# A change to a kernel

A Trainium2 kernel in raw Bass. Each change is traced through the code before it is run; then its result is given, and at the end why.

## The inputs

From the reference program:

~~~python
kernel_name = 'mk_decoder_postln_d2_seqx_r8_2d2056'
~~~

The reference program's inputs, by name, type and shape:

~~~text
x: float32 [2, 512, 128]
ctx_768: float32 [2, 77, 96]
mask_BxS_bf1: bool [2, 512]
mask_BxS2_bf1: bool [2, 77]
L0_attn_w_attn: float32 [128, 384]
L0_attn_w_proj: float32 [128, 128]
L0_xattn_Wq: float32 [128, 128]
L0_xattn_Wk: float32 [96, 128]
L0_xattn_Wv: float32 [96, 128]
L0_xattn_W_film_in: float32 [128, 256]
L0_xattn_b_film_in: float32 [256]
L0_xattn_W_film_out: float32 [128, 256]
L0_xattn_b_film_out: float32 [256]
L0_xattn_g_norm_in: float32 [128]
L0_xattn_b_norm_in: float32 [128]
L0_xattn_g_norm_out: float32 [128]
L0_xattn_b_norm_out: float32 [128]
L0_xattn_g_ffn: float32 [128]
L0_xattn_b_ffn: float32 [128]
L0_xattn_W1: float32 [128, 512]
L0_xattn_b1: float32 [512]
L0_xattn_W2: float32 [512, 128]
L0_xattn_b2: float32 [128]
L0_xattn_log_dt: float32 [128]
L0_xattn_A_re: float32 [128, 64]
L0_xattn_A_im: float32 [128, 64]
L0_xattn_C_re: float32 [128, 64]
L0_xattn_C_im: float32 [128, 64]
L0_xattn_D_skip: float32 [128]
L0_xattn_mod_gate: float32 []
L0_ffn_sim_matrix: float32 [128, 16]
L0_ffn_gates: float32 [16]
L0_ffn_q_proj: float32 [16, 128, 64]
L0_ffn_k_proj: float32 [16, 128, 64]
L0_ffn_v_proj: float32 [16, 128, 64]
L0_ffn_o_proj: float32 [16, 64, 128]
L1_attn_Wq: float32 [64, 128]
L1_attn_Wk: float32 [64, 128]
L1_attn_Wv: float32 [64, 128]
L1_attn_Qc: float32 [8, 64, 64]
L1_attn_Vc: float32 [8, 64, 128]
L1_attn_Wa_w: float32 [512, 128]
L1_attn_Wa_b: float32 [512]
L1_attn_Wo: float32 [128, 1024]
L1_attn_gamma: float32 [128]
L1_attn_beta: float32 [128]
L1_xattn_Wq: float32 [128, 128]
L1_xattn_bq: float32 [128]
L1_xattn_Wk: float32 [96, 128]
L1_xattn_bk: float32 [128]
L1_xattn_Wv: float32 [96, 128]
L1_xattn_bv: float32 [128]
L1_xattn_Wo: float32 [128, 128]
L1_xattn_bo: float32 [128]
L1_ffn_Wg: float32 [128, 16]
L1_ffn_W1: float32 [16, 128, 256]
L1_ffn_b1: float32 [16, 256]
L1_ffn_W11: float32 [16, 128, 256]
L1_ffn_b11: float32 [16, 256]
L1_ffn_W2: float32 [16, 256, 128]
L1_ffn_b2: float32 [16, 128]
L1_ffn_Ws1: float32 [128, 512]
L1_ffn_bs1: float32 [512]
L1_ffn_Ws11: float32 [128, 512]
L1_ffn_bs11: float32 [512]
L1_ffn_Ws2: float32 [512, 128]
L1_ffn_bs2: float32 [128]
~~~

## The kernel

This version passes the check below. Parts that the changes do not touch are left out, as marked.

~~~python
from contextlib import ExitStack
import numpy as np
import concourse.bass as bass
from concourse import mybir
F32 = mybir.dt.float32
BF16 = mybir.dt.bfloat16
U8 = mybir.dt.uint8
U32 = mybir.dt.uint32
ALU = mybir.AluOpType
ACT = mybir.ActivationFunctionType
AX = mybir.AxisListType
P = 128
B, T, C = 2, 512, 128
NT = B * T // P
HT = NT // B
# ... lines 16 to 44 left out
        self.ps, self.filled, self.drained, self.use = ps, filled, drained, use
# ... lines 46 to 54 left out
        self.core, self.uses = core, [0] * BANKS
# ... lines 56 to 66 left out
        self.banks = ctx.enter_context(nc.psum_tensor("banks", [P, BANKS, 512], F32))
        self.bank = [self.banks[:, k] for k in range(BANKS)]
        self.filled = [self.sem(f"bank{k}_filled") for k in range(BANKS)]
        self.drained = [self.sem(f"bank{k}_drained") for k in range(BANKS)]
        self.ring = Ring(self)
# ... lines 72 to 85 left out
    def tile(self, name, shape, dt=F32, ctx=None):
        return (ctx or self.ctx).enter_context(self.nc.sbuf_tensor(name, shape, dt))
    def resident(self, name, shape, dt=F32, ctx=None):
# ... lines 89 to 104 left out
        self.core, self.at, self.end = core, at, end
    def __call__(self, name, shape, dt=F32):
# ... lines 107 to 111 left out
    def resident(self, name, shape, dt=F32):
        self.core.tiles[name] = self(name, shape, dt)
# ... lines 114 to 116 left out
        self.core = core
# ... lines 118 to 127 left out
        self.core = core
# ... lines 129 to 137 left out
    def dve(self, dve, step, src, dst, eps=1e-5, ready=None):
# ... lines 139 to 162 left out
    def act(self, act, step):
        k = self.on_act % 2
        self.on_act += 1
        act.wait_ge(self.variance_ready, self.on_act)
        step(act.activation(self.log[:, k], self.var[:, k], ACT.Ln))
        act.activation(self.root[:, k], self.log[:, k], ACT.Exp, scale=-0.5).then_inc(self.root_ready, 1)
# ... lines 169 to 173 left out
def load_all(core, x):
    io = core.io
    plan = [("lin", "ident", None, F32, None)]
    plan += [("x", x[:, HT * b:HT * b + HT], io["x"][b].rearrange("(i p) c -> p i c", p=P)) for b in range(B)]
    plan += [("lin", n, None, F32, None) for n in ("w_attn", "head_of", "causal", "lin_w_proj")]
# ... lines 179 to 192 left out
    core.ident16, core.bias16 = (core.tile(n, [P, P], BF16) for n in ("ident16", "bias16"))
    core.size = core.tile("x_size", [P, NT + NE])
    core.gates = core.nc.dram_tensor("ea_gates", [NE, B, T], F32, kind="Internal").ap()
    core.rounded, core.w_split = core.sem("ea_operands_rounded"), core.sem("ea_weights_split")
    named = [p for p in plan if p[0] != "x"]
    for group, name, shape, dt, _ in named:
        if name in KEPT:
            core.resident(name, shape or list(io[name].shape), dt)
    core.experts_at = core.room("experts_room", EXPERTS_ROOM, core.experts)
    core.first_at = core.room("first_room", FIRST_ROOM, core.early)
    core.first = Region(core, core.first_at, core.first_at + FIRST_ROOM)
    for group, name, shape, dt, _ in named:
# ... lines 205 to 207 left out
    core.first.resident("near", [P, P, LB])
    plan = send(core, [p if p[0] == "x" else (p[0], whole(core.tiles[p[1]]), io[p[1]] if p[4] is None else p[4])
                for p in plan])
    core.to_load_first = [p for p in plan if p[0] == "ssk"]
    core.to_load = [p for p in plan if p[0] != "ssk"]
def load_waves(core, waves, experts):
    io = core.io
    core.waves_to_load = send(core, [("kernel_dft", whole(waves.resident(n, [P, LT, T])), io[n].rearrange("(l p) f -> p l f", p=P))
                for n in ("cos_lag", "sin_lag")])
    experts.resident("w_qkv", list(io["w_qkv"].shape))
    experts.resident("w_o", [P, NE // 2, P])
    core.experts_to_load = send(core, [("ea", whole(core.tiles["w_qkv"]), io["w_qkv"]),
                ("ea", whole(core.tiles["w_o"]), io["w_o"].rearrange("(j e) d c -> (e d) j c", e=2))])
def whole(tile):
    return tile[tuple(slice(None) for _ in tile.shape)]
def late(core, plan, group, name, shape=None, dt=F32, src=None):
# ... lines 224 to 227 left out
    io, plan = core.io, []
# ... lines 229 to 236 left out
    io, plan = core.io, []
# ... lines 238 to 241 left out
    core.slots = core.nc.dram_tensor("em_slots", [SLOTS * P, ROW], F32, kind="Internal").ap()
    core.results = core.nc.dram_tensor("em_results", [(2 * NT + SLOTS) * P, P], F32, kind="Internal").ap()
    core.pool_dma = [core.sem(f"em_pool_dma{n}_landed") for n in range(NT)]
# ... lines 245 to 254 left out
    for group, _, _ in plan:
        counts[group] = counts.get(group, 0) + 16
    for group, n in counts.items():
        core.loaded[group] = (core.sem(f"{group}_loaded"), n)
    return plan
def linear_attention(core, sb, kernel, x, out):
    H, D = 16, C // 16
    STRIPS, SH = 4, 4
# ... lines 263 to 269 left out
    xT = sb("lin_xT", [P, HT, P])
# ... lines 271 to 277 left out
    strip_head = sb("lin_strip_head", [P, SH])
    same_head = sb("lin_same_head", [P, 2, P])
    exp_of = sb("lin_exp_of", [P, 2, 512])
    relu_of = sb("lin_relu_of", [P, 2, 512])
    q_strip = sb("lin_q_strip", [P, 2, SH, P])
    scores = sb("lin_scores", [P, 2, STRIPS, SH, P])
    state = sb("lin_state", [P, 2, 2, P])
    den = sb("lin_den", [P, 2, P])
    yT = sb("lin_yT", [P, 2, P])
    features = []
    for b in range(B):
        lo, hi = HT * b, HT * b + HT
        features += [(f"q{b}", qT[:, lo:hi], P), (f"k{b}", kT[:, lo:hi], P),
                     (f"ks{b}0", k_rows[:, lo:lo + 2], None), (f"ks{b}1", k_rows[:, lo + 2:hi], None)]
    def order():
        out = [("features", 0), ("score", 0), ("features", 1)]
# ... lines 294 to 304 stand in the diff
    scored = core.banks[:, 0:STRIPS, :].rearrange("p r (j t) -> p r j t", j=SH)
    pads_ready = sem("pads_ready")
    elu_exp = sem("elu_exp")
    k_rows_relu = sem("k_rows_relu")
    elu_done = [sem(f"elu{b}_done") for b in range(B)]
    v_ready = sem("v_ready")
    heads_ready = sem("heads_ready")
    strip_ready = sem("strip_ready")
    scores_ready, scores_masked = sem("scores_ready"), sem("scores_masked")
    summed = sem("summed")
    state_ready = sem("state_ready")
    out_ready = sem("out_ready")
    def strip(r):
        return slice(SW * r, SW * r + SW)
    def half(b):
        return slice(HT * b, HT * b + HT)
# ... lines 321 to 324 left out
    def tensor(pe):
        core.wait_loaded(pe, "x", "lin")
# ... lines 327 to 344 left out
        def score(g):
# ... lines 346 to 352 left out
        def gather(g):
# ... lines 354 to 376 left out
            for side in range(2):
                for j in range(SH):
                    for r in range(STRIPS):
                        w = one_pad[:, strip(j)] if side else v_pad[:, g, r, strip(j)]
                        ins = pe.matmul(s.ps[strip(r), side * P:(side + 1) * P], w, scores[:, g % 2, r, j],
# ... lines 382 to 384 left out
        def project(g):
# ... lines 386 to 389 left out
        return {"features": project_features, "score": score, "gather": gather, "project": project}
    def scalar(act):
        def features_of(b):
# ... lines 393 to 397 left out
            for n in range(4 * b, 4 * b + 4):
                name, _, _ = features[n]
# ... lines 400 to 420 left out
        return {"features": features_of}
    def gpsimd(pool, step):
# ... lines 423 to 430 left out
        def features_of(b):
            for n in range(4 * b, 4 * b + 4):
                name, dst, _ = features[n]
# ... lines 434 to 451 left out
        return {"pads": pads, "strips": strips, "features": features_of}
    def vector(dve, step):
        def heads():
            core.wait_loaded(dve, "x", "lin")
# ... lines 456 to 461 left out
        def features_of(b):
            for n in range(4 * b, 4 * b + 4):
                name, dst, _ = features[n]
# ... lines 465 to 474 left out
        def mask(g):
# ... lines 476 to 478 left out
            dve.tensor_tensor(scores[:, g % 2].rearrange("p r j t -> p (r j) t"),
# ... lines 480 to 488 left out
                              same_head[:, :, :].rearrange("p a c -> p (a c)"), ALU.mult
                              ).then_inc(state_ready, 1)
        def divide(g):
            s = ring[f"y{g}"]
            s.ready(dve)
            step(dve.reciprocal(den[:, g % 2], s.ps[:, P:2 * P]))
            if g >= 2:
                ring[f"o{g - 2}"].ready(dve)
            dve.tensor_tensor(yT[:, g % 2], s.ps[:, 0:P], den[:, g % 2], ALU.mult).then_inc(s.drained, 1)
        def add(g):
            s = ring[f"o{g}"]
            s.ready(dve)
            dve.tensor_tensor(out[:, g], s.ps[:, 0:P], x[:, g], ALU.add).then_inc(s.drained, 1)
            if g % HT == HT - 1:
                s.taken(dve)
        def norm(b):
# ... lines 505 to 513 stand in the diff
K_TOP = 32
class StateSpaceKernel:
    def __init__(self, core, region):
        def sb(name, shape, dt=F32):
            return region("ssk_" + name, shape, dt)
        def sem(name):
            return core.sem("ssk_" + name)
        self.core, self.t = core, core.tiles
        self.wave = [sb(f"near_wave{n}", [P, P, LB]) for n in range(2)]
        self.angle = sb("far_angle", [P, P, LA])
        self.dt = sb("dt", [P, P])
        self.zr = sb("zr", [P, P])
        self.turn = sb("turn", [P, P])
        self.small = [sb(f"small{n}", [P, P]) for n in range(10)]
        self.round = sb("round", [P, 1])
        self.far = self.t["far"]
        self.near = self.t["near"]
# ... lines 531 to 540 left out
        self.near_done, self.far_done = core.sem("near_done"), core.sem("far_done")
        self.taps_out, self.taps_in = core.sem("taps_out"), core.sem("taps_in")
    def half(self, n):
        return slice(n * P // 2, (n + 1) * P // 2)
# ... lines 545 to 567 left out
    def near_turns(self, act, n):
        act.wait_ge(self.turn_ready, 1)
        for b in range(LB):
            act.activation(self.wave[n][:, :, b], self.turn[:, :], ACT.Identity, scale=float(b),
                           bias=self.t["ssk_phase"][:, 1 + n:2 + n]).then_inc(self.angles, 1)
    def far_turns(self, act):
        for a in range(LA):
            act.activation(self.angle[:, :, a], self.turn[:, :], ACT.Identity, scale=float(LB * a),
                           bias=self.t["ssk_phase"][:, 0:1]).then_inc(self.angles, 1)
    def wholes(self, act, which, n):
        act.wait_ge(self.round_ready, 1)
        act.wait_ge(self.angles, LB * (n + 1) if which == "near" else 2 * LB + LA)
# ... lines 580 to 592 left out
    def near_sizes_of(self, act):
        act.wait_ge(self.z_ready, 1)
        for b in range(LB):
            act.activation(self.near[:, :, b], self.zr[:, :], ACT.Exp, scale=float(b)).then_inc(self.sizes, 1)
    def far_sizes_of(self, act, lags):
        act.wait_ge(self.fractions, self.turn_of("far", 1))
        for a in lags:
            act.activation(self.far[:, :, a], self.zr[:, :], ACT.Exp, scale=float(LB * a)
# ... lines 601 to 630 left out
    def sizes_inverted(self, dve, step):
        are, aim = (self.t["modes"][:, n] for n in (0, 1))
        re, im = (self.small[n][:, :] for n in (6, 7))
        step(dve.tensor_tensor(re, are, are, ALU.mult))
        step(dve.tensor_tensor(im, aim, aim, ALU.mult))
        step(dve.tensor_tensor(re, re, im, ALU.add))
        step(dve.reciprocal(re, re))
    def weights(self, dve, step):
        are, aim = (self.t["modes"][:, n] for n in (0, 1))
        em, cm, re, nr, ni, q = (self.small[n][:, :] for n in (4, 5, 6, 8, 9, 1))
        step(dve.tensor_tensor(cm, nr, are, ALU.mult))
        step(dve.tensor_tensor(q, ni, aim, ALU.mult))
        step(dve.tensor_tensor(cm, cm, q, ALU.add))
        dve.scalar_tensor_tensor(cm, cm, 2.0, re, ALU.mult, ALU.mult).then_inc(self.weights_ready, 1)
        step(dve.tensor_tensor(em, ni, are, ALU.mult))
        step(dve.tensor_tensor(q, nr, aim, ALU.mult))
# ... lines 647 to 654 stand in the diff
            for n, weight in enumerate((self.small[5], self.small[4])):
                w = self.wave[n][:, d]
                step.mark(pool.tensor_tensor(w, w, spread(weight[:, d], 2, shape), ALU.mult))
        step.wait()
        for d in parts:
            w = [x[:, d] for x in self.wave]
            step.mark(pool.tensor_tensor(w[0], w[0], w[1], ALU.add))
        step.wait()
        pool.wait_ge(self.sizes, LB)
        for d in parts:
            pool.tensor_tensor(self.near[:, d], self.wave[0][:, d], self.near[:, d], ALU.mult).then_inc(self.near_done, 1)
# ... lines 666 to 678 stand in the diff
                                self.near[:, 32 * j + d], start=True, stop=True, skip_group_check=True)
        ins.then_inc(slot.filled, 1)
    def turn_lags(self, sp, slot, lags):
        slot.taken(sp)
        for j in range(4):
            sp.dma_start(self.scratch[:, 32 * j:32 * j + 32].rearrange("(a b) d -> a b d", b=LB),
                         lags[32 * j:32 * j + 32]).then_inc(self.taps_out, 16)
        sp.wait_ge(self.taps_out, 64)
# ... lines 687 to 693 stand in the diff
    sb, late = core.first, core.tail
    def sem(name):
        return core.sem("xa_" + name)
    ident = t["ident"]
    rows = {n: t["rows"][:, a:b] for n, (a, b) in core.rows.items()}
    bias = {n: t["cols"][:, a:b] for n, (a, b) in core.cols.items()}
    xT = sb("xa_xT", [P, HT, P])
    qT = sb("xa_qT", [P, HT, P])
    k_wide = sb("xa_k_wide", [P, B, H, G])
    v = sb("xa_v", [G, B, P])
    mask_row = sb("xa_mask_row", [1, B, G])
    text_weight = sb("xa_text_weight", [P, NT])
    ones = sb("xa_ones", [1, P])
    score = sb("xa_score", [P, 2, H, G])
    left = sb("xa_left", [P, 2, H, G])
    top = sb("xa_top", [P, 2, 4, H, 8])
    prob = sb("xa_prob", [P, 2, H, G])
    total = sb("xa_total", [P, 2, H])
    mean = sb("xa_mean", [P, NT, G])
    u = sb("xa_u", [P, NT, P])
    film_const = sb("xa_film_const", [P, 2, 2, P])
    norm_cols = sb("xa_norm_cols", [P, 2])
    b1 = sb("xa_b1_moved", [P, 4])
    for name in ("taps", "kernel_re", "kernel_im"):
        late.resident(name, [P, LT, P])
    meanT = late("xa_meanT", [G, NT, P])
    cT = late("xa_cT", [P, NT, P])
    film = late("xa_film", [P, NT, 4, P])
    part = [late(f"xa_part{n}", [P, LT, P]) for n in range(4)]
    yr, yi = part[0], part[2]
    xt = late("xa_xt", [P, NT, P])
    lags = late("xa_lags", [P, LB, HD2])
    h = late("xa_h", [P, NT, P])
    hT = late("xa_hT", [P, NT, P])
# ... lines 728 to 736 stand in the diff
    order = [("mean", 0), ("film", 0), ("forth", 0), ("back", 0), ("mean", 1), ("film", 1), ("up", 0), ("forth", 1),
             ("down", 0), ("back", 1), ("up", 1), ("down", 1)]
    plan = ["taps", "norm_cols", "b1", "kernel_re", "kernel_im"]
    for stage, b in order[:2]:
        plan += work[b][stage]
    ring.update(core.ring.plan(plan, (6, 7)))
    ring.update(core.ring.plan([n for stage, b in order[2:] for n in work[b][stage]], (3, 4, 5, 6, 0, 1, 2, 7)))
    consts_ready, ones_ready = sem("consts_ready"), sem("ones_ready")
    selected, shifted = sem("selected"), sem("shifted")
    exps = sem("exps")
    mean_ready = sem("mean_ready")
    weighed, total_ready = sem("weighed"), sem("total_ready")
    w1_ready = sem("w1_ready")
    carried_ready = sem("carried_ready")
    unit_ready, normed = sem("unit_ready"), sem("normed")
    u_ready = sem("u_ready")
# ... lines 753 to 758 left out
    def half(b):
        return slice(HT * b, HT * b + HT)
# ... lines 761 to 764 left out
    def sync(sp):
        core.kernel.turn_lags(sp, ring["taps"], lags)
    def tensor(pe):
        def consts():
            core.wait_loaded(pe, "xa")
            s = ring["keys"]
# ... lines 771 to 773 left out
            s = ring["values"]
# ... lines 775 to 780 left out
            s = ring["consts"]
            s.claim(pe)
            pe.matmul(s.ps[:, :], ones[:, :], t["film_bias"][:, :], start=True, stop=True).then_inc(s.filled, 1)
        def queries(b):
            pe.wait_ge(x_ready, HT * (b + 1))
# ... lines 786 to 794 left out
        def score(g):
            ring[f"q{g // HT}"].taken(pe)
            if g == 0:
                ring["keys"].taken(pe)
                pe.wait_ge(consts_ready, 2)
# ... lines 800 to 818 left out
        def kernel_of():
            core.wait_loaded(pe, "kernel_dft")
            pe.wait_ge(core.kernel.taps_in, 16)
# ... lines 822 to 836 left out
        def film_of(b):
            ring["values"].taken(pe)
# ... lines 839 to 895 left out
        return {"consts": consts, "queries": queries, "score": score, "taps": lambda: core.kernel.multiply(pe, ring["taps"]),
                "columns": columns_of, "kernel": kernel_of, "mean": mean_of, "film": film_of, "forth": forth,
                "back": back, "up": up_of, "down": down, "busy": lambda: keep_busy(pe, x, 8)}
    def scalar(act, step):
# ... lines 900 to 903 left out
        def values():
            move("values", v[:, :, :], lambda s: s.ps[0:G, 0:B * P])
        def queries(b):
            move(f"xT{b}", xT[:, :])
            move(f"q{b}", qT[:, :])
        def scores(g):
            if g >= 2:
                act.wait_ge(shifted, g - 1)
            move(f"s{g}", score[:, g % 2], lambda s: s.ps[:, 0:H * G].rearrange("p (h g) -> p h g", h=H))
        def exp(g):
# ... lines 914 to 928 left out
        def taps():
            move("taps", lags[:, :, :], lambda s: s.ps[:, :].rearrange("p (d b) -> p b d", b=LB))
# ... lines 931 to 946 left out
        return {"values": values, "queries": queries, "scores": scores, "exp": exp, "context": context, "turned": turned, "gelu": gelu,
                "taps": taps, "columns": columns_of, "kernel": kernel_of, "round": round_experts}
    def gpsimd(pool, step):
        def affine(b):
# ... lines 951 to 954 left out
        def shift(g):
# ... lines 956 to 959 left out
            pool.tensor_tensor(prob[:, k], score[:, k], spread(top[:, k, 0, :, 0], 2, [P, H, G]),
# ... lines 961 to 991 left out
        def move_bias(b):
            pool.wait_ge(x_ready, HT * (b + 1))
# ... lines 994 to 999 left out
        return {"affine": affine, "shift": shift, "weigh": weigh, "average": average, "scale": scale, "skip": skip, "bias": move_bias,
                "add_bias": add_bias, "split": split_experts}
    def vector(dve, step):
        def norm_in(b):
            dve.wait_ge(x_ready, HT * (b + 1))
            core.norm.dve(dve, step, x[:, half(b)], u[:, half(b)], ready=unit_ready)
        def select(g):
            k = g % 2
            ring[f"s{g}"].taken(dve)
            for r in range(K_TOP // 8):
                src = left if r else score
# ... lines 1011 to 1078 left out
        def norm_ff(b):
            core.norm.dve(dve, step, xt[:, half(b)], h[:, half(b)], ready=h_ready)
        def finish(b):
# ... lines 1082 to 1087 left out
            s.taken(dve)
            core.norm.dve(dve, step, xt[:, hb], xt[:, hb])
            step.wait()
            step(dve.tensor_tensor(xt[:, hb], xt[:, hb], spread(rows["g_out"], 1, [P, HT, P]), ALU.mult))
            dve.wait_ge(x_bias_ready, b + 1)
            step(dve.tensor_tensor(xt[:, hb], xt[:, hb], x_bias[:, hb], ALU.add))
            core.norm.dve(dve, step, xt[:, hb], out[:, hb])
            if b < B - 1:
                var, root = core.norm.last()
                step(dve.tensor_tensor(core.size[:, hb], var, root, ALU.mult))
                step.mark(dve.scalar_tensor_tensor(core.size[:, hb], core.size[:, hb], float(C), root, ALU.mult,
                                                   ALU.mult))
        def setup():
            core.wait_loaded(dve, "xa")
            s = ring["keys"]
            s.ready(dve)
# ... lines 1104 to 1110 stand in the diff
            step(dve.tensor_copy(text_weight[:, :], t["mask_text"][:, :]))
            step.mark(dve.tensor_scalar(text_weight[:, :], text_weight[:, :], 1.0 / H, None, ALU.mult))
            step.mark(dve.memset(total[:, :, :], 0.0))
            s = ring["consts"]
            s.ready(dve)
            const = s.ps[:, :].rearrange("p (o k c) -> p o k c", o=2, k=2)
            step.mark(dve.tensor_scalar(film_const[:, :, 0], const[:, :, 0], rows["mod_gate"], 1.0, ALU.mult,
                                        ALU.add))
            dve.tensor_scalar(film_const[:, :, 1], const[:, :, 1], rows["mod_gate"], None, ALU.mult
                              ).then_inc(s.drained, 1)
            s.taken(dve)
            step.wait()
        def move_b1():
            s = ring["b1"]
            s.ready(dve)
            dve.tensor_tensor(b1[:, :], s.ps[:, 0:4], bias["xa_b1"], ALU.add).then_inc(s.drained, 1)
        def begin():
            dve.memset(ones[:, :], 1.0).then_inc(ones_ready, 1)
        return {"begin": begin, "setup": setup, "norm_in": norm_in, "select": select, "invert": invert, "b1": move_b1,
                "film": film_of, "scale": scale, "multiply": multiply, "combine": combine, "modulate": modulate,
                "norm_ff": norm_ff, "finish": finish}
    return {"sync": sync, "tensor": tensor, "scalar": scalar, "gpsimd": gpsimd, "vector": vector}
def first_layers(core, x, mid, out):
    nc = core.nc
    lin_at = core.first.end - LIN_ROOM
    core.tail = Region(core, lin_at, core.first.end)
    experts = Region(core, core.experts_at, core.experts_at + EXPERTS_ROOM)
    kernel = core.kernel = StateSpaceKernel(core, experts)
    waves = Region(core, core.experts_at, core.experts_at + 2 * LT * T * 4)
    load_waves(core, waves, Region(core, waves.end, waves.end + 2 * LT * T * 4))
# ... lines 1141 to 1165 stand in the diff
            two["taps"]()
            two["columns"]()
            two["queries"](1)
            two["score"](4)
            two["kernel"]()
            two["score"](5)
            two["mean"](0)
            two["film"](0)
            two["score"](6)
            two["score"](7)
            two["forth"](0)
            two["back"](0)
            two["mean"](1)
            two["film"](1)
            two["up"](0)
            two["forth"](1)
            two["down"](0)
            two["back"](1)
            two["up"](1)
            two["down"](1)
            two["busy"]()
        @block.scalar
        def _(act):
            step = core.steps(act, "act")
            one, two = lin["scalar"](act), ssm["scalar"](act, step)
            kernel.issue_loads(act)
            load_exp_and_log(act)
            kernel.rates(act)
            kernel.small_waves(act)
            one["features"](0)
            one["features"](1)
# ... lines 1197 to 1202 stand in the diff
            kernel.near_sizes_of(act)
            kernel.load_waves(act)
            for which in ("near", "far"):
                for n in range(2):
# ... lines 1207 to 1229 stand in the diff
            two["exp"](4)
            two["scores"](6)
            two["exp"](5)
            two["scores"](7)
            two["exp"](6)
            two["round"]()
            two["exp"](7)
            core.norm.act(act, step)
            two["context"](1)
            two["turned"](0)
            two["gelu"](0)
            load_exp_and_log(act)
            core.norm.act(act, step)
            two["turned"](1)
            core.norm.act(act, step)
            two["gelu"](1)
            load_exp_and_log(act)
            for _ in range(2 * B - 1):
                core.norm.act(act, step)
            core.keep("act", step)
        @block.gpsimd
        def _(pool):
            step = core.steps(pool, "pool")
            one, two = lin["gpsimd"](pool, step), ssm["gpsimd"](pool, step)
            kernel.constants(pool)
            one["pads"]()
            for g in range(NT):
                one["strips"](g)
                if g == 1:
# ... lines 1259 to 1269 stand in the diff
                if g + 1 < NT and g + 1 != HT:
                    two["shift"](g + 1)
                two["average"](g)
                if g + 1 == HT:
                    two["shift"](HT)
                elif g == HT:
                    two["skip"](0)
            two["skip"](1)
            for b in range(B):
                two["bias"](b)
            two["add_bias"](0)
            for n in range(3):
                two["split"](n)
            two["add_bias"](1)
            core.keep("pool", step)
        @block.vector
        def _(dve):
            step = core.steps(dve, "dve")
            one, two = lin["vector"](dve, step), ssm["vector"](dve, step)
            kernel.turns(dve, step)
# ... lines 1290 to 1297 stand in the diff
                    one["mask"](g + 1)
                if g == 0:
                    kernel.sizes_inverted(dve, step)
# ... lines 1301 to 1306 stand in the diff
                    kernel.fraction(dve, "far", g - 4)
                if g:
                    one["add"](g - 1)
# ... lines 1310 to 1322 stand in the diff
            two["invert"](3)
            two["select"](4)
            two["norm_in"](1)
            two["film"](0)
            two["select"](5)
            two["invert"](4)
            two["select"](6)
            two["invert"](5)
            two["multiply"](0)
            two["combine"](0)
            two["select"](7)
            two["invert"](6)
            two["invert"](7)
            two["modulate"](0)
            two["norm_ff"](0)
            two["film"](1)
# ... lines 1339 to 1347 left out
NE, HD = 16, 64
def expert_attention(core, x, out):
    nc = core.nc
    t = core.tiles
    with ExitStack() as ctx:
        def sb(name, shape, dt=F32):
# ... lines 1354 to 1359 left out
        xT = sb("xT", [P, NT, P])
# ... lines 1361 to 1395 left out
        ring = core.ring.plan(["xT0", "size", "xT1", "logit"], range(4, BANKS))
        ring.update(core.ring.plan([f"unit{g}_{j}" for g in range(NT) for j in range(PAIRS)], range(4)))
        plan = []
# ... lines 1399 to 1403 left out
        ring.update(core.ring.plan(plan, (4, 5, 6)))
        ring.update(core.ring.plan(["gateT0", "gateT1", "out0"], (7,)))
        ring.update(core.ring.plan(["out1"], (3,)))
# ... lines 1407 to 1414 left out
        def half(b):
            return slice(HT * b, HT * b + HT)
        keep_busy = KeepBusy(core, 4)
        with nc.Block() as block:
            @block.sync
            def _(sp):
# ... lines 1421 to 1425 left out
                for b in range(B):
                    for n in range(2):
                        one = core.gates[n:NE:2, b, :]
                        sp.dma_start(wide[HD * n:HD * n + HD, :, b, :], one.partition_broadcast(HD)
                                     ).then_inc(gates_spread, 16)
            @block.tensor
            def _(pe):
# ... lines 1433 to 1454 left out
                def project(g, j):
# ... lines 1456 to 1473 left out
                def score(g):
# ... lines 1475 to 1507 left out
                for g in range(NT):
                    if g % HT == 0:
                        ring[f"xT{g // HT}"].taken(pe)
                    project(g, 0)
                    if g >= 3:
                        attend(g - 3)
                    project(g, 1)
                    project(g, 2)
                    if g >= 2:
                        score(g - 2)
                    for j in (3, 4, 5):
                        project(g, j)
                    if g >= 2:
                        turn_prob(g - 2)
                    project(g, 6)
                    if g >= 1:
                        turn_rows(g - 1)
                    project(g, 7)
# ... lines 1526 to 1538 left out
                score(NT - 2)
# ... lines 1540 to 1545 left out
                score(NT - 1)
# ... lines 1547 to 1554 left out
            def _(act):
# ... lines 1556 to 1626 left out
                for b in range(B):
                    core.norm.act(act, step)
# ... lines 1629 to 1647 left out
            def _(dve):
# ... lines 1649 to 1653 left out
                var, root = core.norm.last()
# ... lines 1655 to 1757 left out
                def finish(b):
# ... lines 1759 to 1770 left out
                    core.norm.dve(dve, step, res[:, half(b)], out[:, half(b)])
# ... lines 1772 to 1806 left out
NP = NH // 2
# ... lines 1808 to 1811 left out
def gated_attention(core, x, out):
    nc = core.nc
    t = core.tiles
    with ExitStack() as ctx:
        def sb(name, shape, dt=F32):
# ... lines 1817 to 1822 left out
        xT = sb("xT", [P, NT, P])
# ... lines 1824 to 1842 left out
        scores = two("scores", 2, NP, P)
# ... lines 1844 to 1849 left out
        plan = ["vw"]
        for b in range(B):
            plan += [f"xT{b}", f"ql{b}", f"k{b}", f"vr{b}"]
        def order():
            out = [("front", 0), ("front", 1), ("size", 0), ("size", 1), ("front", 2), ("mid", 0)]
            for g in range(NT):
                out += [("front", g + 3)] if g + 3 < NT else []
                out += [("last", g - 1)] if g >= 1 else []
                out += [("mid", g + 1)] if g + 1 < NT else []
                out += [("back", g)]
            return out + [("last", NT - 1)]
        stage_banks = {"front": ["z", "q"], "mid": ["s0", "s1", "kt"], "back": ["mix", "st"], "last": ["y"]}
        stage_banks["size"] = ["ksize"]
        for stage, g in order():
            plan += [f"{n}_{g}" for n in stage_banks[stage] if not (n == "st" and g % HT == HT - 1)]
        ring = core.ring.plan(plan, range(BANKS))
# ... lines 1866 to 1881 left out
        def half(b):
            return slice(HT * b, HT * b + HT)
        def blocks(ap):
            return ap.rearrange("p h (n c) -> p h n c", c=BLK)
        def own(n):
            return slice(HC * n, HC * n + HC)
# ... lines 1888 to 1890 left out
        with nc.Block() as block:
# ... lines 1892 to 1895 left out
            def _(pe):
# ... lines 1897 to 1932 left out
                def front(g):
                    s = ring[f"z_{g}"]
                    s.claim(pe)
                    for p in range(NP):
                        cols = slice(p * P, (p + 1) * P)
# ... lines 1938 to 1947 left out
                def mid(g):
# ... lines 1949 to 1978 left out
                def back(g):
# ... lines 1980 to 1993 left out
                    for n in range(2):
                        ins = pe.matmul(s.ps[own(n), :], v_rows[:, g], scores[:, k, n], start=first, stop=True,
# ... lines 1996 to 2015 left out
                stages = {"size": size, "front": front, "mid": mid, "back": back, "last": last}
                for stage, g in order():
                    stages[stage](g)
                keep_busy(pe, x, 3)
            @block.scalar
            def _(act):
# ... lines 2022 to 2028 left out
                for b in range(B):
                    core.norm.act(act, step)
# ... lines 2031 to 2084 left out
                def mid(g):
# ... lines 2086 to 2118 left out
                mid(0)
                for g in range(NT):
# ... lines 2121 to 2126 left out
                    if g + 1 < NT:
                        mid(g + 1)
                    back(g)
                    if g in (HT + 1, NT - 1):
                        core.norm.act(act, step)
                core.keep("act", step)
            @block.gpsimd
            def _(pool):
                step = core.steps(pool, "pool")
                pool.memset(ones[:, :], 1.0).then_inc(ones_ready, 1)
                pool.memset(scores[:, :, :, :, :], 0.0).then_inc(zeroed, 1)
# ... lines 2138 to 2163 left out
            def _(dve):
                step = core.steps(dve, "dve")
                core.wait_loaded(dve, "ga")
                for b in range(B):
                    hb = half(b)
                    core.norm.dve(dve, step, x[:, hb], xn[:, hb])
# ... lines 2170 to 2238 left out
                def mid(g):
# ... lines 2240 to 2243 left out
                    for n in range(2):
                        s = ring[f"s{n}_{g}"]
                        s.ready(dve)
                        dve.copy_predicated(scores[:, g % 2, n], t["causal_bits"][:, :, :],
# ... lines 2248 to 2286 left out
                mid(0)
                scan(2)
                for g in range(NT):
# ... lines 2290 to 2294 left out
                    if g + 1 < NT:
                        mid(g + 1)
# ... lines 2297 to 2302 left out
                    if g in (HT + 1, NT - 1):
                        hb = half(g // (NT - 1))
                        core.norm.dve(dve, step, res[:, hb], out[:, hb])
                step.wait()
                core.keep("dve", step)
def cross_attention(core, x, out):
    nc = core.nc
    t = core.tiles
    H, D = 16, C // 16
    CLAMP = 10000.0
    AHEAD = 4
    STRIPS, SH = 4, 4
    SW = P // STRIPS
    with ExitStack() as ctx:
        def sb(name, shape, dt=F32):
# ... lines 2318 to 2323 left out
        xT = sb("xT", [P, NT, P])
        qT = sb("qT", [P, NT, P])
        keys = sb("keys", [P, B, G])
# ... lines 2327 to 2339 left out
        def order():
            out = [("score", 0), ("score", 1), ("score", 2), ("turn", 0)]
            for g in range(NT):
                out += [("score", g + 3)] if g + 3 < NT else []
                out += [("turn", g + 1)] if g + 1 < NT else []
                out += [("sum", g)]
                out += [("project", g - 1)] if g else []
            return out + [("project", NT - 1)]
        stage_banks = {"score": [], "turn": ["t0", "t1", "t2", "t3"], "sum": ["o"], "project": ["w"]}
        plan = ["keys", "values", "xT0", "q0", "bias", "xT1", "q1"]
        for stage, g in order():
            plan += [f"{n}_{g}" for n in stage_banks[stage]]
        ring = core.ring.plan(plan, range(STRIPS, BANKS))
        core.slots_cleared = core.sem("slots_cleared")
# ... lines 2354 to 2360 left out
        def half(b):
            return slice(HT * b, HT * b + HT)
        def strip(r):
            return slice(SW * r, SW * r + SW)
# ... lines 2365 to 2367 left out
        with nc.Block() as block:
# ... lines 2369 to 2376 left out
            def _(pe):
                core.wait_loaded(pe, "ca")
                s = ring["keys"]
# ... lines 2380 to 2382 left out
                s = ring["values"]
# ... lines 2384 to 2388 left out
                def queries(b):
# ... lines 2390 to 2399 left out
                def score(g):
# ... lines 2401 to 2417 left out
                def total(g):
                    s = ring[f"o_{g}"]
                    s.claim(pe)
                    if g == 0:
                        pe.wait_ge(ones_ready, 1)
                        ring["values"].taken(pe)
# ... lines 2424 to 2433 left out
                def project(g):
# ... lines 2435 to 2438 left out
                queries(0)
# ... lines 2440 to 2443 left out
                queries(1)
                stages = {"score": score, "turn": turn, "sum": total, "project": project}
                for stage, g in order():
                    stages[stage](g)
                keep_busy(pe, x, 4)
            @block.scalar
            def _(act):
# ... lines 2451 to 2460 left out
                def exp(g):
# ... lines 2462 to 2470 left out
                for g in range(2):
                    exp(g)
                turn(0)
                exp(2)
                for g in range(NT):
                    if g + 1 < NT:
                        turn(g + 1)
                    if g + 3 < NT:
                        exp(g + 3)
                    if g == HT:
                        core.norm.act(act, step)
                core.norm.act(act, step)
# ... lines 2483 to 2508 left out
            def _(dve):
# ... lines 2510 to 2513 left out
                s = ring["keys"]
                s.ready(dve)
                dve.tensor_scalar(keys[:, :, :].rearrange("p b g -> p (b g)"), s.ps[:, 0:B * G], bias["bk"],
                                  float(D) ** -0.5, ALU.add, ALU.mult).then_inc(s.drained, 1)
                s.taken(dve)
                for b in range(B):
                    dve.tensor_tensor(k_strip[:, b], spread(keys[:, b], 1, [P, SH, G]),
                                      spread(strip_head[:, :], 2, [P, SH, G]), ALU.mult).then_inc(strips_ready, 1)
                def values():
                    s = ring["values"]
# ... lines 2524 to 2551 left out
                def add(g):
# ... lines 2553 to 2555 left out
                    if g % HT == HT - 1:
                        s.taken(dve)
                        hb = half(g // HT)
                        core.norm.dve(dve, step, res[:, hb], out[:, hb])
# ... lines 2560 to 2563 left out
                values()
# ... lines 2565 to 2580 left out
EM_LOADS = [slice(e, e + 6) for e in range(0, NU, 6)]
# ... lines 2582 to 2587 left out
def expert_mlp(core, x, out):
    nc = core.nc
    t = core.tiles
    with ExitStack() as ctx:
        def sb(name, shape, dt=F32):
# ... lines 2593 to 2600 left out
        xT = sb("xT", [P, NT, P])
# ... lines 2602 to 2611 left out
        begin = sb("begin", [P, NE])
# ... lines 2613 to 2642 left out
        plan = []
# ... lines 2644 to 2655 left out
        ring = core.ring.plan(plan, range(BANKS))
# ... lines 2657 to 2663 left out
        weighed, out_ready = sem("weighed"), sem("out_ready")
# ... lines 2665 to 2668 left out
        def half(b):
            return slice(HT * b, HT * b + HT)
# ... lines 2671 to 2682 left out
        with nc.Block() as block:
            @block.sync
            def _(sp):
# ... lines 2686 to 2696 left out
                for b in range(B):
                    sp.wait_ge(out_ready, HT * (b + 1))
# ... lines 2699 to 2815 left out
            def _(act):
# ... lines 2817 to 2872 left out
                for _ in range(B):
                    core.norm.act(act, step)
# ... lines 2875 to 2906 left out
            def _(dve):
# ... lines 2908 to 2956 left out
                step(dve.tensor_tensor(begin[:, :], end[:, :], tiles[:, :], ALU.subtract))
                step(dve.scalar_tensor_tensor(run[:, :, :], spread(begin[:, :], 2, [P, NE, NT]), float(P), run[:, :, :],
# ... lines 2959 to 2995 left out
                def gather(name, b):
# ... lines 2997 to 3002 left out
                gather("y_0", 0)
# ... lines 3004 to 3031 left out
                for b in range(B):
                    gather(f"b2{b}", b)
                ring["b21"].taken(dve)
                gather("y_1", 1)
# ... lines 3036 to 3044 left out
                core.norm.dve(dve, step, acc[:, half(0)], out[:, half(0)], ready=out_ready)
# ... lines 3046 to 3048 left out
                core.norm.dve(dve, step, acc[:, half(1)], out[:, half(1)], ready=out_ready)
# ... lines 3050 to 3063 left out
    for n, _ in names:
# ... lines 3065 to 3067 left out
def program(nc, io, out):
    with ExitStack() as ctx:
        core = Core(nc, ctx, io)
        core.result, core.stored = out, core.sem("stored")
        core.norm = Norm(core)
        core.rows, core.cols = places(ROWS, ROW_SIZE, P), places(COLS, COL_SIZE, 1)
        x = [core.tile(f"x{n}", [P, NT, P]) for n in range(2)]
        core.experts = ctx.enter_context(ExitStack())
        core.early = ctx.enter_context(ExitStack())
# ... lines 3077 to 3079 left out
        core.late = ctx.enter_context(ExitStack())
# ... lines 3081 to 3090 left out
        with nc.Block() as block:
            @block.sync
            def _(sp):
                for sem, n in core.loaded.values():
                    sp.wait_ge(sem, n)
def lay_out(inputs):
# ... lines 3097 to 3111 left out
    a["lag_a"] = np.tile(np.arange(LA, dtype=np.float32) * LB, (P, 1))
    a["lag_b"] = np.tile(np.arange(LB, dtype=np.float32), (P, 1))
# ... lines 3114 to 3150 left out
def kernel(**inputs):
# ... lines 3152 to 3163 left out
~~~

## The check

Each version is built for the chip and then run in the instruction-level simulator with its race detector on. The run must end, and the outputs must be finite and agree with the reference within bounds. A version can fail by a data race, a semaphore race, a deadlock, NaN or inf, wrong values, a read of memory that it has not written, or a refusal by the build. The simulator fills memory that was never written with NaN and refuses most reads of bytes that still belong to an earlier tile.

## Change 1, to the kernel above

~~~diff
--- before.py
+++ after.py
@@ -294,11 +294,16 @@
         for g in range(NT):
             out += [("score", g + 1)] if g + 1 < NT else []
             out += [("gather", g)]
+            out += [("consts", 0)] if g == 0 else []
             out += [("project", g - 1)] if g else []
         return out + [("project", NT - 1)]
-    stage_banks = {"features": ["xT", "q", "k", "ks0", "ks1"], "score": [], "gather": ["y"], "project": ["o"]}
+    stage_banks = {"features": ["xT", "q", "k", "ks0", "ks1"], "score": [], "gather": ["y"], "project": ["o"],
+                   "consts": ["keys", "values", "consts"]}
     plan = []
     for stage, g in order():
+        if stage == "consts":
+            plan += stage_banks[stage]
+            continue
         plan += [f"{n[:2]}{g}{n[2:]}" if stage == "features" else f"{n}{g}" for n in stage_banks[stage]]
     ring = core.ring.plan(plan, range(STRIPS, BANKS - 1))
     running = core.bank[BANKS - 1][:, 0:2 * P]
@@ -505,9 +510,11 @@
             core.norm.dve(dve, step, out[:, half(b)], out[:, half(b)], ready=out_ready)
         return {"heads": heads, "features": features_of, "mask": mask, "carry": carry, "divide": divide, "add": add,
                 "norm": norm}
-    return {"tensor": tensor, "scalar": scalar, "gpsimd": gpsimd, "vector": vector, "order": order, "ready": out_ready}
+    return {"tensor": tensor, "scalar": scalar, "gpsimd": gpsimd, "vector": vector, "order": order, "ready": out_ready,
+            "ring": ring}
 NMODE, HD2, G = 64, 32, 77
 LA, LB = 32, 16
+NEAR_PARTS, FAR_PARTS = 16, 32
 LT = T // P
 ROUND = 12582912.0
 SELECTED = -3.3e38
@@ -647,8 +654,8 @@
         step(dve.tensor_tensor(em, em, q, ALU.subtract))
         dve.scalar_tensor_tensor(em, em, 2.0, re, ALU.mult, ALU.mult).then_inc(self.weights_ready, 1)
     def near_product(self, pool, step):
-        parts = [slice(32 * j, 32 * j + 32) for j in range(4)]
-        shape = [P, 32, LB]
+        parts = [slice(8 * j, 8 * j + 8) for j in range(NEAR_PARTS)]
+        shape = [P, 8, LB]
         pool.wait_ge(self.weights_ready, 2)
         pool.wait_ge(self.sines, self.turn_of("near", 1))
         for d in parts:
@@ -666,13 +673,13 @@
     def far_product(self, pool):
         pool.wait_ge(self.sines, self.turn_of("far", 1))
         pool.wait_ge(self.sizes, LB + LA)
-        for j in range(8):
-            d = slice(16 * j, 16 * j + 16)
+        for j in range(FAR_PARTS):
+            d = slice(4 * j, 4 * j + 4)
             pool.tensor_tensor(self.far[:, d], self.angle[:, d], self.far[:, d], ALU.mult).then_inc(self.far_done, 1)
     def multiply(self, pe, slot):
         slot.claim(pe)
-        pe.wait_ge(self.near_done, 4)
-        pe.wait_ge(self.far_done, 8)
+        pe.wait_ge(self.near_done, NEAR_PARTS)
+        pe.wait_ge(self.far_done, FAR_PARTS)
         for d in range(P // 4):
             for j in range(4):
                 ins = pe.matmul(slot.ps[32 * j:32 * j + LA, d * LB:(d + 1) * LB], self.far[:, 32 * j + d],
@@ -687,7 +694,7 @@
         sp.dma_start(self.t["taps"][:, :, :], self.scratch.rearrange("(l p) d -> p l d", p=P)
                      ).then_inc(self.taps_in, 16)
         sp.wait_ge(self.taps_in, 16)
-def cross_attention_ssm(core, x, x_ready, out):
+def cross_attention_ssm(core, x, x_ready, early_ring, out):
     nc = core.nc
     t = core.tiles
     H = 4
@@ -728,9 +735,10 @@
     x_bias = late("xa_x_bias", [P, NT, P])
     w1 = late("xa_w1_scaled", [P, 4 * P])
     up = t["far"][:, :, :].rearrange("p a b -> p (a b)").rearrange("p (j g t) -> p j g t", j=4, g=NT)
-    plan = ["keys", "values", "consts", "xT0", "q0"] + [f"s{g}" for g in range(HT)]
+    plan = ["xT0", "q0"] + [f"s{g}" for g in range(HT)]
     plan += ["xT1", "q1"] + [f"s{g}" for g in range(HT, NT)]
     ring = core.ring.plan(plan, range(6))
+    ring.update(early_ring)
     work = {b: {"mean": [f"meanT{b}"], "film": [f"c{b}"] + [f"film{g}" for g in range(HT * b, HT * b + HT)],
                 "forth": [f"xr{b}", f"xi{b}"], "back": [f"y{b}"],
                 "up": [f"hT{b}"] + [f"up{b}{j}" for j in range(4)], "down": [f"down{b}"]} for b in range(B)}
@@ -1104,7 +1112,7 @@
             for b in range(B):
                 dve.tensor_tensor(k_wide[:, b], spread(s.ps[:, b * G:(b + 1) * G], 1, [P, H, G]),
                                   spread(t["head4_of"][:, :], 2, [P, H, G]), ALU.mult
-                                  ).then_inc(consts_ready if b else s.drained, 1)
+                                  ).then_inc(s.drained if b else consts_ready, 1)
             step(dve.tensor_copy(mask_row[:, :, :], t["mask_ctx"][0:1, :, :]))
             dve.tensor_scalar(mask_row[:, :, :], mask_row[:, :, :], 1.0, -VERY_LOW, ALU.subtract,
                               ALU.mult).then_inc(consts_ready, 1)
@@ -1141,25 +1149,27 @@
     high_and_low = Region(core, core.experts_at, waves.end)
     core.w_high, core.w_low = (high_and_low(f"w_qkv_{n}", [P, NE // 2, 3 * HD], F32R) for n in ("high", "low"))
     lin = linear_attention(core, Region(core, lin_at, core.first.end), kernel, x, mid)
-    ssm = cross_attention_ssm(core, mid, lin["ready"], out)
+    ssm = cross_attention_ssm(core, mid, lin["ready"], lin["ring"], out)
     assert core.first.at <= lin_at
     with nc.Block() as block:
         @block.sync
         def _(sp):
             core.issue_loads(sp)
-            sp.wait_ge(kernel.near_done, 4)
+            sp.wait_ge(kernel.near_done, NEAR_PARTS)
             for group, dst, src in core.waves_to_load:
                 sp.dma_start(dst, src).then_inc(core.loaded[group][0], 16)
             ssm["sync"](sp)
-            sp.wait_ge(kernel.far_done, 8)
+            sp.wait_ge(kernel.far_done, FAR_PARTS)
             for group, dst, src in core.experts_to_load:
                 sp.dma_start(dst, src).then_inc(core.loaded[group][0], 16)
         @block.tensor
         def _(pe):
             one, two = lin["tensor"](pe), ssm["tensor"](pe)
             for stage, g in lin["order"]():
-                one[stage](g)
-            two["consts"]()
+                if stage == "consts":
+                    two["consts"]()
+                else:
+                    one[stage](g)
             two["queries"](0)
             for g in range(HT):
                 two["score"](g)
@@ -1197,6 +1207,8 @@
             for n in range(2):
                 kernel.near_turns(act, n)
                 kernel.wholes(act, "near", n)
+                if n == 0:
+                    two["values"]()
             kernel.far_turns(act)
             for n in range(2):
                 kernel.wholes(act, "far", n)
@@ -1207,23 +1219,23 @@
                     kernel.sine(act, which, n)
             load_exp_and_log(act)
             kernel.far_sizes_of(act, range(LA))
-            for _ in range(3):
+            for _ in range(2):
                 core.norm.act(act, step)
-            two["values"]()
             two["queries"](0)
             two["scores"](0)
             two["scores"](1)
+            two["exp"](0)
+            two["scores"](2)
             two["taps"]()
             two["columns"]()
-            two["queries"](1)
-            two["exp"](0)
-            two["scores"](2)
             two["exp"](1)
             two["scores"](3)
+            two["queries"](1)
+            core.norm.act(act, step)
             two["exp"](2)
             two["scores"](4)
+            two["exp"](3)
             two["kernel"]()
-            two["exp"](3)
             two["scores"](5)
             two["context"](0)
             core.norm.act(act, step)
@@ -1259,11 +1271,12 @@
                     one["features"](1)
             kernel.near_product(pool, step)
             kernel.far_product(pool)
-            two["affine"](0)
             two["shift"](0)
             for g in range(NT):
                 two["weigh"](g)
-                if g == HT:
+                if g == 3:
+                    two["affine"](0)
+                elif g == HT:
                     two["scale"](0)
                 elif g == HT + 1:
                     two["affine"](1)
@@ -1290,8 +1303,8 @@
             one["heads"]()
             kernel.steps_to_weights(dve, step)
             one["features"](0)
+            two["begin"]()
             one["mask"](0)
-            two["begin"]()
             for g in range(NT):
                 one["carry"](g)
                 if g + 1 < NT:
@@ -1301,6 +1314,8 @@
                 elif g == 1:
                     kernel.weights(dve, step)
                 one["divide"](g)
+                if g == 0:
+                    two["setup"]()
                 if g in (1, 2):
                     kernel.fraction(dve, "near", g - 1)
                 elif g in (4, 5):
@@ -1310,13 +1325,12 @@
             one["add"](NT - 1)
             for b in range(B):
                 one["norm"](b)
-            two["setup"]()
-            two["norm_in"](0)
             two["select"](0)
             two["select"](1)
             two["invert"](0)
             two["select"](2)
             two["invert"](1)
+            two["norm_in"](0)
             two["select"](3)
             two["invert"](2)
             two["b1"]()
~~~

### Trace

1. The hunks, in order.
 - Linear attention `order()` gains `("consts", 0)` after `("gather", 0)`. Its ring plan on banks 4, 5, 6 gains `keys`, `values`, `consts`.
 - The returned dict gains `"ring": ring`, and `NEAR_PARTS, FAR_PARTS = 16, 32` appear.
 - `near_product` and `far_product` are cut finer. `multiply` waits 16 and 32.
 - `cross_attention_ssm` takes `early_ring`. Its plan on banks 0-5 loses three names, then `ring.update(early_ring)`.
 - In `setup`, the increments of `consts_ready` and `s.drained` swap between b=0 and b=1.
 - SP waits use the new constants. PE calls `two["consts"]` inside the linear order.
 - ACT: `values` moves early, the third norm moves later, and exps, scores, taps and columns are reordered.
 - Pool: `affine(0)` moves to g == 3.
 - DVE: `begin` goes before `mask(0)`, `setup` after `divide(0)`, and `norm_in(0)` after `invert(1)`.

2. Linear ring, by hand. Features take indices 0-9: `xT0` bank 4, `q0` bank 5, `k0` bank 6, `ks00` bank 4, `ks01` bank 5, `xT1` bank 6, `q1` bank 4, `k1` bank 5, `ks10` bank 6, `ks11` bank 4. Then `y0` 5, `keys` 6, `values` 4, `consts` 5, `y1` 6, `o0` 4, `y2` 5. The last are `y7` (index 26, bank 6), `o6` (27, bank 4) and `o7` (28, bank 5). Does this stall? `consts` needs `y0` drained, which `divide(0)` does before `setup`. `y1` needs `keys` drained, which `setup` does before DVE's g=1. `o0` needs `values` drained by ACT, and PE issues values before score(2). ACT reaches `two["values"]()` after `near_turns(0)` and `wholes`; DVE's near fraction 0 follows them. No cycle shows in the printed lines.

3. `begin` and `setup`. `ones` is written before `mask(0)`, hence before PE's constants can need it. The targets `k_wide`, `mask_row`, `total` and `film_const` come from `sb`, which is `core.first`; `assert core.first.at <= lin_at` keeps them below the linear tiles. Early writing overlays nothing live.

4. The swap in `setup`. `consts_ready` reaches 2 from b=0 and from `mask_row`, while `drained` now rises on b=1, the last bank read. PE `score(0)` does `ring["keys"].taken(pe)` and `pe.wait_ge(consts_ready, 2)`, so both halves of `k_wide` are covered. DVE's queue is strict FIFO by the Trainium skill's PSUM page. The new order suits the earlier reuse of bank 6 by `y1`.

5. Part counts. Near: 16 slices of 8 cover 128, each with one increment, and the waits ask 16. Far: 32 slices of 4 cover 128, and the waits ask 32. `self.near[:, d]` has shape [128, 8, 16], matching `shape`. This closes.

6. `ring.update(early_ring)`. The argument is `lin["ring"]`, which is the whole dictionary. Which names does it hold? `f"{n[:2]}{g}{n[2:]}"` for the features gives `xT0`, `q0`, `k0`, `ks00`, ..., `xT1`, `q1`. The second layer's plan is `["xT0", "q0"]` + s0..s3 + `["xT1", "q1"]` + s4..s7. The names `xT0`, `q0`, `xT1` and `q1` are in both. An update replaces the new slots (banks 0, 1, 0, 1) with the finished slots of linear attention: `xT0` on bank 4 use 1, `q0` on bank 5, `xT1` on bank 6, `q1` on bank 4. Does a later update restore them? The plan on `(6, 7)` and the work plan hold `taps`, `norm_cols`, `b1`, `kernel_re`, `kernel_im`, `meanT`, `c`, `film`, `xr`, `xi`, `y`, `hT`, `up`, `down`. They restore `y0` and `y1` only. The collision stands.

7. Following it into `queries(0)`. PE waits `x_ready` for HT, set by the first linear norm on DVE. Behind that norm in DVE order lie `add(6)` and `add(7)`, so bank 4's old reader is done and PE's writes to it are harmless to the past. ACT then runs `move(f"xT{b}", xT[:, :])` through the stale slot. Its threshold on `filled[4]` was met when linear attention filled bank 4 the first time, and that semaphore has since passed many uses. So the wait does not name the new transposes.

8. Is there another order between PE's new write of bank 4 and ACT's read? ACT comes from two `core.norm.act`, which wait on DVE's `variance_ready`. DVE's second linear norm does not wait for PE's `queries(0)`, so no printed chain runs from those transposes to ACT. The Trainium skill's PSUM page warns that a TensorE write and a ScalarE read of one bank need a semaphore and that the hardware does not arbitrate.

9. The other direction. The q matmul must read `xT` after ACT's copy. The wait in `queries` is left out, but the printed form for the next stage is `ring[f"q{g // HT}"].taken(pe)`. With the stale `q0` slot, `drained[5]` is long past its first use, so PE `score(0)` reads `qT` with nothing ordering it after ACT's write. This is a second unordered pair, in SBUF. On a schedule where PE runs ahead, which is likely while ACT is in the second norm, PE reads `xa_xT` or `xa_qT` bytes still unwritten, that is NaN.

10. Later counts. Banks 0 and 1 had two uses each reserved for `xT` and `q` that nobody fills or drains. Later claims there, in the plan `(3, 4, 5, 6, 0, 1, 2, 7)`, would wait for drains that never come, a possible hang. Bank 4 gets extra increments, so `s2`'s waits can be met by the wrong fill. Both come after step 8.

11. Remaining reorderings. ACT's third norm sits after `scores(3)` and `queries(1)`, while DVE's `norm_in(0)` sits after `invert(1)`, before `select(3)`. ACT reaches `scores(3)` once `shifted` is 2, which comes from `select(1)` and Pool's `shift(1)`, both ahead of `norm_in(0)`. Pool's `affine(0)` follows `weigh(3)`, which needs ACT's `exp(3)`, after that norm. `kernel` and `taps` precede nothing that `norm_in(0)` waits for in printed lines. No cycle is seen here.

12. Weighing. The name collision is certain: four slots point at old bank uses whose waits are already met. First met is `queries(0)`: PE and ACT touch bank 4 and `xT`/`qT` with no order between them on any schedule. A read of unwritten `xT` is the near alternative, since PE probably arrives first; the hang lies further on. The forecast is a data race.

Verdict before the run: it fails with a data race (chance of passing: 4 in 100).

### Result

The version failed with a data race.

~~~text
PsumBankConflict: PSUM bank conflict (core 0): Activation READ(banks) and the earlier PE WRITE(banks) both use PSUM bank 4, partitions 0-31, and nothing orders them: the earlier instruction is PE instruction #362 and engine Activation is only synchronized with PE instructions through #352.
Prior Instruction I-657 :  PE Matmult wait:S[bank4_drained]>=10 out=[dt.float32@banks_set+2048:[[4096, 128], [1, 308]]] in=[dt.float32@xa_k_wide_111_set:[[616, 128], [1, 308]], dt.float32@xa_qT_110_set+256:[[512, 128], [1, 128]]] start_tensor_calc=True stop_tensor_calc=False tile_size=(128, 128) tile_position=(0, 0) 
Current Instruction I-1341 : ACT TensorCopy wait:S[bank4_filled]>=1 out=[dt.float32@xa_xT_109_set:[[512, 128], [1, 512]]] in=[dt.float32@banks_set+2048:[[4096, 128], [1, 512]]]  update:S[bank4_drained]++1
~~~

## Trying a fix

Step 6 already found this: `ring.update(early_ring)` replaces the second layer's `xT0`. Hence I-1341, the Activation copy into `xa_xT`, waits `bank4_filled` >= 1 and reads bank 4 while PE #362 (I-657), which the claim `bank4_drained` >= 10 fits as `s2`, writes it. Only `keys`, `values` and `consts` should cross.

~~~diff
--- before.py
+++ after.py
@@ -739,5 +739,5 @@
     plan += ["xT1", "q1"] + [f"s{g}" for g in range(HT, NT)]
     ring = core.ring.plan(plan, range(6))
-    ring.update(early_ring)
+    ring.update({n: early_ring[n] for n in ("keys", "values", "consts")})
     work = {b: {"mean": [f"meanT{b}"], "film": [f"c{b}"] + [f"film{g}" for g in range(HT * b, HT * b + HT)],
                 "forth": [f"xr{b}", f"xi{b}"], "back": [f"y{b}"],
~~~

With three names copied, `xT0`, `q0`, `xT1` and `q1` keep their slots on banks 0 and 1, so each wait names its own fill or drain. Bank 4 has ten linear uses, which agrees with the claim of `s2`. The remaining risk is in the reordered streams, above all the early `values` and the later norm, whose helper bodies are partly left out. No cycle shows in the printed lines, so a pass is likely. Chance of passing: 80 in 100.

The patched version passed the check.

The run confirms that the patched version passes, though it was not run on a chip. The one-line patch cures the fault: `xT0`, `q0`, `xT1` and `q1` keep the slots of their own plan, and no order beyond the waits already written is added. All of the change's reordering stays. No run tested the finer parts or any reordering alone, so none of these is proven by itself.

## Why change 1 failed

The rule comes from the code: a slot's name selects its bank and its wait counts. Before the change the second layer planned `keys`, `values` and `consts` itself and merged nothing from linear attention. A chip would be harmed: the Trainium skill's PSUM page says that colliding accesses are not arbitrated and that colliding reads return wrong data, and even apart in time the copy need not hold the transposes.

The trace in hindsight. Step 6 decided it, and step 7 holds for the copy that the message names. Step 11 has one false sentence: `taps` does precede something that `norm_in(0)` waits for, since ACT runs `two["taps"]()` before its third `core.norm.act`. No cycle comes of it, as the pass shows.

Steps 8 and 12 stress the transposes of `queries(0)` against ACT's copy. The reported writer is the later `score(2)` matmul, so the first pair is likely unordered too but unnamed. The unordered `qT` of step 9 fits PE's running ahead to tile 2; the NaN there and the hang of step 10 were not seen in a run. The patched version has neither, as its four slots are its own. The pass also settles, in the simulator, the stall and cycle doubts of steps 2 and 11.

To carry over. When a change merges one layer's dictionary of bank slots into another's, list the keys of both and check that no shared name, such as `xT0` or `q0`, replaces a slot that the receiving layer still has to use.
